# A change to a kernel

A Trainium2 kernel in raw Bass for eight cores. Each change is traced through the code before it is run; then its result is given, and at the end why.

## The inputs

The reference program's inputs, by name, type and shape, before any split over the cores:

~~~text
x: float32 [64, 128, 256]
ctx_1024: float32 [64, 128, 256]
L0_xattn_igate_w: float32 [8, 768]
L0_xattn_igate_b: float32 [8]
L0_xattn_fgate_w: float32 [8, 768]
L0_xattn_fgate_b: float32 [8]
L0_xattn_ln_scale: float32 [256]
L0_ffn_w1: float32 [1024, 256]
L0_ffn_conv_w: float32 [1024, 1, 3]
L0_ffn_conv_b: float32 [1024]
L0_ffn_w2: float32 [256, 1024]
~~~

## The kernel

This version passes the check below. Parts that the changes do not touch are left out, as marked.

~~~python
from contextlib import ExitStack
import concourse.bass as bass
from concourse import mybir
ALU = mybir.AluOpType
ACT = mybir.ActivationFunctionType
AX = mybir.AxisListType
F32 = mybir.dt.float32
BF16 = mybir.dt.bfloat16
F16 = mybir.dt.float16
P = 128
CORES = 8
HEADS = 8
MAGIC = 1.5 * 2.0 ** 23
MASKED = -1e30
LN_EPS = 1e-5
CELL_EPS = 1e-6
TINY = 1e-5
XSCALE = 1024.0
class Count:
    def __init__(self, sem):
        self.sem, self.n = sem, 0
    def inc(self, instruction):
        instruction.then_inc(self.sem, 1)
        self.n += 1
def build_program(nc, x, ctx_in, igate_w, igate_b, fgate_w, fgate_b, ln_scale, w1, conv_w, conv_b, w2, out):
    B, S, D = x.shape
    DH = D // HEADS
    HID = w1.shape[0]
    KC = D // P
    HC = HID // P
    SEQS = 4
    GROUPS = B // SEQS
    PAIRS = B // 2
    UNITS = 2 * PAIRS
    HALF = HEADS // 2
    ROWS = B * HEADS
    GATES = 2 * HEADS
    TOK = SEQS * S
    WIN = 3 * ROWS - HEADS
    CELL = DH + 1
    WN = HID * D // P
    RING = 4
    WARM = 5
    WARM_GATES = 16
    WARM_FFN = 8
    WARM_TAIL = 8
    WARM_CELL = 4
    UNPACKED = 2
    def slot(c):
        return c + (c >= 4) + (c >= 7)
    MAXIMA = ((slot(0), 3, slot(3) + 1), (slot(3) + 1, 6, slot(6) + 1), (slot(6) + 1, 7, HC + 2))
    assert S == P and DH == 32 and TOK == 512 and HC == 8 and 2 * ROWS == P
    with ExitStack() as stack:
        def sb(name, shape, dt):
            return stack.enter_context(nc.sbuf_tensor(name, shape, dt))
        def sem(name):
            return stack.enter_context(nc.semaphore(name))
        ident_f = sb("ident_f", [P, P], F32)
# ... lines 59 to 66 left out
        half_neg = sb("half_neg", [P, B], F32)
# ... lines 68 to 84 left out
        rs1 = sb("rs1", [P, B], F32)
        xn = sb("xn", [P, B, D], F32)
        qk = sb("qk", [P, B, 2 * KC, S], F32)
        q_heads = sb("q_heads", [P, RING, KC, HALF, S], F32)
        z = sb("z", [ROWS, S], F32)
        zmin = sb("zmin", [ROWS, S], F32)
        softp = sb("softp", [ROWS, S], F32)
# ... lines 92 to 95 left out
        floor_exp = sb("floor_exp", [ROWS, S], F32)
# ... lines 97 to 102 left out
        keys2 = sb("keys2", [2 * ROWS, B, S], BF16)
        rows2 = sb("rows2", [2 * ROWS, HEADS, S], BF16)
        floor_t = sb("floor_t", [P, B, HEADS], F32)
        decay = sb("decay", [P, 2, 2, HALF * S], F32)
        cmat = sb("cmat", [P, 2, 2, HALF, S], F32)
        rowabs = sb("rowabs", [P, HEADS], F32)
        norm = sb("norm", [P, HEADS], F32)
        rnorm = sb("rnorm", [P, HEADS], F32)
# ... lines 111 to 137 left out
        gate_raw = hid[0:GATES, 0, 0:2, :].rearrange("p c n -> p (c n)")[:, 0:3 * D]
        gate_qc = hid[0:GATES, 0, 2:3, :].rearrange("p c n -> p (c n)")
        bank = [stack.enter_context(nc.psum_tensor(f"bank{i}", [P, 512], F32)) for i in range(4)]
        b_hid = stack.enter_context(nc.psum_tensor("hidden", [P, 2, 512], F32))
        b_score = stack.enter_context(nc.psum_tensor("score", [P, 2, 512], F32))
        b_dec, b_gate, b_cell, b_tr = bank
        dec_bank = [b_dec[:], b_hid[:, 1, :]]
        qk_bank = [b_tr, b_dec, b_score[:, 0, :], b_score[:, 1, :]]
        b_out = [b_gate[:, 0:D], b_gate[:, D:2 * D], b_tr[:, 0:D], b_tr[:, D:2 * D]]
        hid_bank = [b_hid[:, 0, :], b_hid[:, 1, :], b_score[:, 0, :], b_score[:, 1, :]]
        gate_in = sem("gate_in")
        bias_in = sem("bias_in")
        small_in = sem("small_in")
# ... lines 151 to 154 left out
        idents = sem("idents")
# ... lines 156 to 162 left out
        w_factor = sem("w_factor")
        w_rounded = [sem("w1_rounded"), sem("w2_rounded")]
        w_cut = sem("w_cut")
        zeroed = sem("zeroed")
        selected = sem("selected")
        keys2_ready = sem("keys2_ready")
        keys_clear = sem("keys_clear")
        keys_landed = [sem(f"keys_landed{i}") for i in range(B)]
        q_ready = sem("q_ready")
        w1_q = sem("w1_q")
        w2_q = sem("w2_q")
        w_tr = sem("w_tr")
# ... lines 175 to 179 left out
        qk_ready = sem("qk_ready")
# ... lines 181 to 186 left out
        floor_tp = sem("floor_tp")
        floor_done = sem("floor_done")
# ... lines 189 to 192 left out
        decayed = sem("decayed")
        scores = sem("scores")
        cmat_ready = sem("cmat_ready")
        cell_psum = sem("cell_psum")
# ... lines 197 to 214 left out
        xt_ready = sem("xt_ready")
# ... lines 216 to 238 left out
        N_GATE, N_BIAS, N_SMALL = 2, 2, 3
        UNIT = ((True, 0), (True, 1), (False, 0), (False, 1), (True, 2), (True, 3), (False, 2), (False, 3))
        ORDER = ((0, 1, 2, 6, 7, 3, 4, 5), (1, 0, 3, 2, 5, 6, 7, 4))
        POOL_SCALES = ((0, 1, 2, 3, 4, 5), (0, 2, 4))
        DVE_SCALES = ((7, 6), (1, 3, 6, 5, 7))
        ACT_ROUNDS = ((0, 1, 2), (1, 0, 2, 6))
        DVE_ROUNDS = ((6, 7, 3, 4, 5), (3, 5, 7, 4))
        def step_of(lists, g, c):
            return sum(len(lists[k]) for k in range(g)) + lists[g].index(c) + 1
        POOL_RIGHT = ((0, 3), (0, 5), (0, 7), (1, 1), (1, 3), (1, 5), (1, 7))
        DVE_RIGHT = [(g, c) for g in range(GROUPS) for c in range(HC) if (g, c) not in POOL_RIGHT]
        POOL_CELLS = 5
        turn_bank = [b_tr, b_gate]
        @block.sync
        def _(sp):
            def load_x(g):
                mine = slice(g * SEQS, (g + 1) * SEQS)
                sp.dma_start(x_in[:, mine, :], x[mine].rearrange("b s d -> s b d")).then_inc(x_landed[g], 16)
            def load_context(g):
                mine = slice(g * SEQS, (g + 1) * SEQS)
                sp.dma_start(ctx_rows[:, mine, :], ctx_in[mine].rearrange("b s d -> s b d")).then_inc(ctx_landed[g], 16)
            load_x(0)
            load_context(0)
            load_x(1)
            load_context(1)
            sp.dma_start(w_raw[:, 0, :].rearrange("p (c d) -> p c d", c=HC),
                         w1.rearrange("(c p) d -> p c d", p=P)).then_inc(w1_in, 16)
            for c in range(KC):
                sp.dma_start(w_raw[:, 1, c * HID:(c + 1) * HID], w2[c * P:(c + 1) * P, :]).then_inc(w2_in[c], 16)
            sp.dma_start(ln_row[:], bass.AP(ln_scale.tensor, 0, [[0, P], [1, D]])).then_inc(small_in, 16)
            with nc.allow_non_contiguous_dma(reason="taps, once"):
                sp.dma_start(conv_raw[:], conv_w.rearrange("(c p) a k -> p c (a k)", p=P)).then_inc(small_in, 16)
                sp.dma_start(conv_bias[:], conv_b.rearrange("(c p) -> p c", p=P)).then_inc(small_in, 16)
            sp.wait_ge(keys_clear, 1)
            sp.wait_ge(parts_ready, 1)
            for i in range(UNPACKED, B):
                for k, part in enumerate((part0, part1, part2)):
                    sp.dma_start(keys2[k * HEADS:(k + 1) * HEADS, i, :],
                                 part[i * HEADS:(i + 1) * HEADS, :]).then_inc(keys_landed[i], 16)
            for p in range(PAIRS):
                sp.wait_ge(result, 2 * p + 2)
                sp.dma_start(out[2 * p:2 * p + 2].rearrange("b s d -> s b d"),
                             mid[:, 2 * p:2 * p + 2, :]).then_inc(stored, 16)
            sp.wait_ge(stored, 16 * PAIRS)
        @block.tensor
        def _(pe):
            def keep_warm(n, to=b_hid[:, 0, 0:P]):
                pe.wait_ge(idents, 1)
                for k in range(n):
                    pe.matmul(to, ident_f[:], ident_f[:], start=True, stop=True)
            def turn_gate_weights():
                pe.wait_ge(gate_q, 1)
                for c in range(2 * KC):
                    mm = pe.transpose(b_cell[:, c * GATES:(c + 1) * GATES], gate_qc[:, c * P:(c + 1) * P],
                                      ident_f[0:GATES, 0:GATES])
                mm.then_inc(gate_tr, 1)
            def turn_qk(u):
                to = qk_bank[u % 4]
                of_ctx, pair = UNIT[u]
                src = ctx_rows if of_ctx else xn
                if u >= 4:
                    pe.wait_ge(qk_ready, u - 3)
                if of_ctx:
                    pe.wait_ge(ctx_landed[2 * pair // SEQS], 16)
                else:
                    pe.wait_ge(normed1, 2 * pair + 2)
                for k in range(2):
                    for c in range(KC):
                        at = (k * KC + c) * S
                        mm = pe.transpose(to[:, at:at + S], src[:, 2 * pair + k, c * P:(c + 1) * P], ident_f[:])
                mm.then_inc(qk_psum, 1)
            def gate(u):
                if u == 0:
                    pe.wait_ge(gate_ev, 1)
                pe.wait_ge(qk_ready, u + 1)
                of_ctx, pair = UNIT[u]
                first = KC if of_ctx else 0
                for i in (2 * pair, 2 * pair + 1):
                    at = ROWS - HEADS - HEADS * i
                    for c in range(first, first + KC):
                        mm = pe.matmul(b_gate[:, 0:S], gate_wt[:, c, at:at + 2 * ROWS], qk[:, i, c, :],
                                       start=u == 0 and i == 2 * pair and c == first,
                                       stop=u == UNITS - 1 and i == 2 * pair + 1 and c == first + KC - 1)
                if u == UNITS - 1:
                    mm.then_inc(gates_psum, 1)
            def total_weights():
                pe.wait_ge(w_sum, 1)
                pe.matmul(b_tr[:, 0:2], ones_f[:], w_abs[:, 0:2], start=True, stop=False)
                for c in range(1, KC):
                    mm = pe.matmul(b_tr[:, 1:2], ones_f[:], w_abs[:, 1 + c:2 + c], start=False, stop=c == KC - 1)
                mm.then_inc(w_tot, 1)
            def turn_weights(w, n):
                pe.wait_ge(w1_q if w == 0 else w2_q, 1)
                if w:
                    pe.wait_ge(xt_ready, B)
                elif n:
                    pe.wait_ge(w_ev, 1)
                else:
                    pe.wait_ge(qk_ready, UNITS)
                dst = turn_bank[w * n][:].bitcast(F16)
                for k in range(8):
                    mm = pe.transpose(dst[:, k * P:(k + 1) * P], w_tern[:, w, (8 * n + k) * P:(8 * n + k + 1) * P],
                                      ident_h[:])
                mm.then_inc(w_tr, 1)
            def turn_floor():
                pe.wait_ge(floor_ready, 1)
                pe.transpose(b_gate[:, 2 * S:2 * S + ROWS], floor_exp[:], ident_f[0:ROWS, 0:ROWS]).then_inc(floor_tp, 1)
            def exponents(i, c):
                heads = slice(HALF * c, HALF * (c + 1))
                at = HEADS * i + HALF * c
                if i == 0 and c == 0:
                    pe.wait_ge(qk_ready, UNITS)
                    pe.wait_ge(masks, 1)
                if i:
                    pe.wait_ge(decayed, 2 * (i - 1) + c + 1)
                pe.matmul(dec_bank[c], ident_b[:], mask[:].rearrange("p j s -> p (j s)"), start=True, stop=False)
                if i == 0 and c == 0:
                    pe.wait_ge(selectors, 1)
                    pe.wait_ge(parts_ready, 1)
                if i < UNPACKED:
                    pe.matmul(dec_bank[c], keys01[:], row_of[:, at:at + HALF].unsqueeze(2).broadcast_to([P, HALF, S]),
                              start=False, stop=False)
                if i == 0:
                    pe.wait_ge(spread01, 2 * c + 2)
                pe.matmul(dec_bank[c], seq_of[:, i:i + 1].broadcast_to([P, S]),
                          rows01[:, heads, :].rearrange("p j s -> p (j s)"), start=False, stop=False)
                if i == 0:
                    pe.wait_ge(selected, 1)
                    pe.wait_ge(spread2, 1 + c)
                if c == 0 and i < UNPACKED:
                    pe.wait_ge(keys2_ready, i + 1)
                elif c == 0:
                    pe.wait_ge(keys_landed[i], 3 * 16)
                pe.matmul(dec_bank[c], keys2[:, i, :], rows2[:, heads, :].rearrange("p j s -> p (j s)"),
                          start=False, stop=True).then_inc(exponent, 1)
            def score(i, c):
                pe.wait_ge(q_ready, i + 1)
                if i:
                    pe.wait_ge(cmat_ready, 2 * (i - 1) + c + 1)
                pe.matmul(b_score[:, c, :], qk[:, i, KC + c, :], q_heads[:, i % RING, c].rearrange("p r s -> p (r s)"),
                          start=True, stop=True).then_inc(scores, 1)
            def values(i):
                if i % SEQS == 0:
                    pe.wait_ge(vals_ready, i // SEQS + 1)
                if i:
                    pe.wait_ge(cell_step, 4 * i)
                for h in range(HEADS):
                    if h % HALF == 0:
                        pe.wait_ge(cmat_ready, 2 * i + h // HALF + 1)
                    mm = pe.matmul(b_cell[:, CELL * h:CELL * (h + 1)], cmat[:, i % 2, h // HALF, h % HALF, :],
                                   vals[:, i, h, :], start=True, stop=True)
                mm.then_inc(cell_psum, 1)
            def turn_ffn_in(i):
                pe.wait_ge(low_ready, i + 1)
                if i >= 2:
                    pe.wait_ge(xt_ready, i - 1)
                elif i:
                    pe.wait_ge(floor_done, 1)
                else:
                    pe.wait_ge(w_ev, 2)
                dst = turn_bank[i % 2][:].bitcast(F16)
                for a in range(2):
                    for c in range(KC):
                        k = a * KC + c
                        mm = pe.transpose(dst[:, k * S:(k + 1) * S], halves[:, i, a, c * P:(c + 1) * P], ident_h[:])
                mm.then_inc(xt_psum, 1)
            def hidden(g, c):
                if c == 0:
                    pe.wait_ge(w_ev, 2)
                    pe.wait_ge(xt_ready, SEQS * g + SEQS)
                n = HC * g + c
                if n >= 4:
                    pe.wait_ge(conv_done[n % 2], (n - 4) // 2 + 1)
                elif n >= 2:
                    pe.wait_ge(cmat_ready, 2 * B)
                for k in range(2 * KC):
                    mm = pe.matmul(hid_bank[c % 4], w1t[:, k % KC, c * P:(c + 1) * P], xt[:, g, k, :],
                                   start=k == 0, stop=k == 2 * KC - 1)
                mm.then_inc(hid_psum, 1)
            def turn_max(g):
                pe.wait_ge(absmax, len(MAXIMA) * (g + 1))
                if g == 0:
                    pe.wait_ge(decayed, 2 * B)
                for i in range(SEQS):
                    mm = pe.transpose(b_dec[:, i * P:(i + 1) * P], hid[:, g, HC + 2, i * S:(i + 1) * S], ident_f[:])
                mm.then_inc(max_t, 1)
            def spread_scale(g):
# ... lines 426 to 430 left out
                for i in range(SEQS):
                    mm = pe.transpose(b_cell[:, i * S:(i + 1) * S], q4[:, i:i + 1].broadcast_to([P, P]), ident_f[:])
                mm.then_inc(scale_psum, 1)
            def ffn_out(g, k):
                c = ORDER[g][k]
                if k == 0 and g == 0:
                    pe.wait_ge(floor_done, 1)
                    pe.wait_ge(w_ev, 4)
                if c in ACT_ROUNDS[g]:
                    pe.wait_ge(act_rounded, step_of(ACT_ROUNDS, g, c))
                else:
                    pe.wait_ge(dve_rounded, step_of(DVE_ROUNDS, g, c))
                for i in range(SEQS):
                    if k == 0 and g and i % 2 == 0:
                        pe.wait_ge(result, SEQS * (g - 1) + i + 2)
                    mm = pe.matmul(b_out[i], hq[:, c, i * S:(i + 1) * S], w2t[:, c, :], start=k == 0 and i % 2 == 0,
                                   stop=k == HC - 1 and i % 2 == 1)
                    if k == HC - 1 and i % 2:
                        mm.then_inc(ffn_psum, 1)
# ... lines 450 to 464 left out
            turn_qk(7)
            gate(6)
            gate(7)
            score(0, 0)
            score(0, 1)
            keep_warm(WARM_GATES)
            turn_floor()
            for i in range(B):
                exponents(i, 0)
                if i:
                    score(i, 0)
                exponents(i, 1)
                if i:
                    score(i, 1)
                if i in (5, 6):
                    turn_weights(0, i - 5)
                if i:
                    values(i - 1)
                if i == 2:
                    total_weights()
                if i in (6, 7):
                    turn_ffn_in(i - 6)
            keep_warm(WARM_CELL)
            turn_ffn_in(2)
            turn_ffn_in(3)
            values(B - 1)
# ... lines 491 to 526 left out
        def _(act):
            def load_gates():
                act.dma_start(gate_raw[0:HEADS, :], igate_w).then_inc(gate_in, 16)
                act.dma_start(gate_raw[HEADS:GATES, :], fgate_w).then_inc(gate_in, 16)
                with nc.allow_non_contiguous_dma(reason="biases, once"):
                    for j, b in enumerate((igate_b, fgate_b)):
                        act.dma_start(gate_bias[j * ROWS:(j + 1) * ROWS, :],
                                      bass.AP(b.tensor, 0, [[0, B], [1, HEADS], [1, 1]])).then_inc(bias_in, 16)
            def copy_qk(u):
                of_ctx, k = UNIT[u]
                pair = slice(2 * k, 2 * k + 2)
                half = slice(KC, 2 * KC) if of_ctx else slice(0, KC)
                act.wait_ge(qk_psum, u + 1)
                act.activation(qk[:, pair, half, :], qk_bank[u % 4][:].rearrange("p (k c s) -> p k c s", k=2, c=KC),
                               ACT.Copy).then_inc(qk_ready, 1)
            def clear_heads():
                act.wait_ge(idents, 1)
                act.activation(q_heads[:, 0:RING // 2].rearrange("p k c r s -> p (k c r s)"),
                               half_neg[:, 0:1].broadcast_to([P, RING // 2 * KC * HALF * S]), ACT.Copy,
                               scale=0.0).then_inc(zeroed, 1)
            def fill_selectors():
                act.wait_ge(selectors, 1)
                act.activation(rows2[0:ROWS], head_of[0:ROWS].unsqueeze(2).broadcast_to([ROWS, HEADS, S]), ACT.Copy)
                act.activation(keys2[ROWS:], seq_of[ROWS:].unsqueeze(2).broadcast_to([ROWS, B, S]),
                               ACT.Copy).then_inc(selected, 1)
            def keys_last_part(i):
                if i == 0:
                    act.wait_ge(parts_ready, 1)
                act.activation(keys2[0:ROWS, i, :], part2[0:ROWS], ACT.Copy,
                               scale=seq_of_f[0:ROWS, i:i + 1]).then_inc(keys2_ready, 1)
            def spread_heads(i):
                act.wait_ge(qk_ready, UNIT.index((False, i // 2)) + 1)
                if i == 0:
                    act.wait_ge(zeroed, 2)
                if i >= RING:
                    act.wait_ge(scores, 2 * (i - RING) + 2)
                for r in range(HALF):
                    rows = slice(DH * r, DH * (r + 1))
                    ins = act.activation(q_heads[rows, i % RING, :, r, :], qk[rows, i, 0:KC, :], ACT.Copy)
                ins.then_inc(q_ready, 1)
            def log_sigmoid():
                act.wait_ge(z_ready, 1)
                act_step.inc(act.activation(softp[:], z[:], ACT.Abs))
                act.wait_ge(act_step.sem, act_step.n)
                act_step.inc(act.activation(softp[:], softp[:], ACT.Exp, scale=-1.0))
                act.wait_ge(act_step.sem, act_step.n)
                act.activation(softp[:], softp[:], ACT.Ln, bias=1.0).then_inc(softp_ready, 1)
            def floor_of():
                act.wait_ge(floor_in, 1)
                act.activation(floor_exp[:], floor_log[:], ACT.Exp).then_inc(floor_ready, 1)
            def copy_weights(w, n):
# ... lines 578 to 582 left out
                else:
                    to = w2t[:, :, n * P:(n + 1) * P]
                    src = src.rearrange("p (c h) -> p c h", c=HC)
                act.activation(to, src, ACT.Copy).then_inc(w_ev, 1)
            def round_weights():
                act.wait_ge(w_factor, 1)
                act.activation(w_raw[:, 1, :], w_raw[:, 1, :], ACT.Copy, bias=MAGIC,
                               scale=w_scale[:, 1:2]).then_inc(w_rounded[1], 1)
            def decays(i, c):
                act.wait_ge(exponent, 2 * i + c + 1)
                if i >= 2:
                    act.wait_ge(cmat_ready, 2 * (i - 2) + c + 1)
                act.activation(decay[:, i % 2, c, :], dec_bank[c], ACT.Exp).then_inc(decayed, 1)
            def quantise_mid(p):
                act.wait_ge(scale3, p + 1)
                for i in (2 * p, 2 * p + 1):
                    act.activation(xn[:, i, :], xn[:, i, :], ACT.Copy, bias=MAGIC, scale=q3[:, i:i + 1]).then_inc(magic3, 1)
            def high(i):
                act.wait_ge(deq_ready, i + 1)
                act.activation(halves[:, i, 0, :], xn[:, i, :], ACT.Copy).then_inc(high_ready, 1)
            def copy_xt(i):
                act.wait_ge(xt_psum, i + 1)
                act.activation(xt[:, i // SEQS, :, (i % SEQS) * S:(i % SEQS + 1) * S],
                               turn_bank[i % 2][:].bitcast(F16)[:, 0:2 * D].rearrange("p (c s) -> p c s", c=2 * KC),
                               ACT.Copy).then_inc(xt_ready, 1)
            def middle_tap(g, c):
                act.wait_ge(hid_psum, HC * g + c + 1)
                act.activation(hid[:, g, slot(c), :], hid_bank[c % 4], ACT.Identity, bias=conv_bias[:, c:c + 1],
                               scale=tap[:, c, 1:2]).then_inc(mid_tap, 1)
            def right_part(g, c):
                n = POOL_RIGHT.index((g, c))
                if n >= 2:
                    act.wait_ge(right_added, n - 1)
                act.activation(right[:, n % 2, :], hid_bank[c % 4], ACT.Copy, scale=tap[:, c, 2:3]).then_inc(right_ready, 1)
            def middle_taps(g, c):
                middle_tap(g, c)
                middle_tap(g, c + 1)
                if (g, c + 1) in POOL_RIGHT:
                    right_part(g, c + 1)
            def silu(g, c):
                act.wait_ge(conv_done[c % 2], (HC * g + c) // 2 + 1)
                act.activation(hid[:, g, slot(c), :], hid[:, g, slot(c), :], ACT.Silu).then_inc(silu_done, 1)
            def round_hidden(g, c):
# ... lines 626 to 634 left out
                act.wait_ge(act_step.sem, act_step.n)
                act.activation(hq[:, c, :], hid[:, g, slot(c), :], ACT.Copy, bias=-MAGIC).then_inc(act_rounded, 1)
            def copy_scale(g):
                act.wait_ge(scale_psum, g + 1)
                act.activation(q4_rows[:, g, :], b_cell[:], ACT.Copy).then_inc(scale_rows, 1)
            load_gates()
            act.preload_act_table_set("natural_log_exp_and_others")
            clear_heads()
            for u in range(UNITS):
                copy_qk(u)
            spread_heads(0)
            log_sigmoid()
            fill_selectors()
            floor_of()
            keys_last_part(0)
            spread_heads(1)
            for i in range(B):
                decays(i, 0)
                if i + 1 < UNPACKED:
# ... lines 654 to 657 left out
                    high(0)
                    high(1)
                decays(i, 1)
                if i + 2 < B:
                    spread_heads(i + 2)
                if i == 3:
                    round_weights()
                if i in (5, 6):
# ... lines 666 to 714 left out
        def _(pool):
            def step(ins):
                pool_step.inc(ins)
                pool.wait_ge(pool_step.sem, pool_step.n)
            def first_constants():
                for t, v in ((ident_f, 0.0), (ident_b, 0.0), (ident_h, 0.0), (half_neg, -0.5), (mask, 0.0),
                             (ones_f, 1.0)):
                    ins = pool.memset(t[:], v)
                step(ins)
                for t in (ident_f, ident_b, ident_h):
                    ins = pool.affine_select(out=t[:], in_=t[:], compare_op=ALU.not_equal, fill=1.0, base=0,
                                             pattern=[[-1, P]], channel_multiplier=1)
                ins.then_inc(idents, 1)
            def more_constants():
                pool.affine_select(out=mask[:], in_=mask[:], compare_op=ALU.is_ge, fill=MASKED, base=0,
                                   pattern=[[0, HALF], [1, P]], channel_multiplier=-1).then_inc(masks, 1)
                pool.memset(vals[:, :, :, DH:], 1.0)
            def clear_heads():
                pool.memset(q_heads[:, RING // 2:], 0.0).then_inc(zeroed, 1)
            def rstd(mv, ve, rs, lo, n):
                step(pool.tensor_scalar(ve[:, lo:lo + n], mv[:, lo:lo + n, 1], LN_EPS, 1.0, ALU.add, ALU.mult))
                return pool.tensor_tensor(rs[:, lo:lo + n], ve[:, lo:lo + n], half_neg[:, 0:n], ALU.pow)
            def rstd_x(g):
                pool.wait_ge(stats1, g + 1)
                rstd(mv1, ve1, rs1, SEQS * g, SEQS).then_inc(rstd1, 1)
            def copy_vals(g):
                pool.wait_ge(ctx_landed[g], 16)
                for i in range(SEQS * g, SEQS * g + SEQS):
                    ins = pool.tensor_copy(vals[:, i, :, 0:DH], ctx_rows[:, i, :].rearrange("p (h e) -> p h e", h=HEADS))
                ins.then_inc(vals_ready, 1)
# ... lines 745 to 759 left out
            def rstd_cell(i):
                pool.wait_ge(moments2, i + 1)
                rstd(mv2, ve2, rs2, i, 1).then_inc(rstd2, 1)
            def rstd_mid(p):
                pool.wait_ge(stats3, p + 1)
                rstd(mv3, ve3, rs3, 2 * p, 2).then_inc(rstd3, 1)
            def low(i):
                pool.wait_ge(high_ready, i + 1)
                pool.tensor_tensor(halves[:, i, 1, :], xn[:, i, :], halves[:, i, 0, :], ALU.subtract).then_inc(low_ready, 1)
            def add_right(g, c):
                n = POOL_RIGHT.index((g, c))
                t = hid[:, g, slot(c), :].rearrange("p (b s) -> p b s", b=SEQS)
                r = right[:, n % 2, :].rearrange("p (b s) -> p b s", b=SEQS)
                pool.wait_ge(right_ready, n + 1)
                pool.tensor_tensor(t[:, :, :S - 1], t[:, :, :S - 1], r[:, :, 1:], ALU.add).then_inc(right_added, 1)
            def scale_hidden(g, c):
                pool.wait_ge(scale_rows, g + 1)
                pool.tensor_tensor(hid[:, g, slot(c), :], hid[:, g, slot(c), :], q4_rows[:, g, :],
                                   ALU.mult).then_inc(pool_scaled, 1)
            first_constants()
            clear_heads()
            more_constants()
            rstd_x(0)
            rstd_x(1)
            copy_vals(0)
            copy_vals(1)
            pool.wait_ge(vals_ready, 2)
            pool.memset(keys2[0:ROWS, UNPACKED:], 0.0).then_inc(keys_clear, 1)
            rows_last_part()
            for i in range(POOL_CELLS):
# ... lines 790 to 818 left out
        def _(dve):
            def step(ins):
                dve_step.inc(ins)
                dve.wait_ge(dve_step.sem, dve_step.n)
            def clear():
                dve.memset(gate_wt[:], 0.0)
            def gate_weights():
                dve.wait_ge(gate_in, 16 * N_GATE)
                dve.tensor_copy(gate_qc[:, 0:D], gate_raw[:, 0:D])
                dve.tensor_tensor(gate_qc[:, D:2 * D], gate_raw[:, D:2 * D], gate_raw[:, 2 * D:],
                                  ALU.add).then_inc(gate_q, 1)
# ... lines 830 to 852 left out
            def norm_x(i):
                dve.wait_ge(rstd1, i // SEQS + 1)
                dve.tensor_scalar(xn[:, i, :], x_in[:, i, :], mv1[:, i, 0:1], rs1[:, i:i + 1],
                                  ALU.subtract, ALU.mult).then_inc(normed1, 1)
            def sum_weights(k):
                dve.wait_ge(w1_in if k == 0 else w2_in[k - 1], 16)
                raw = w_raw[:, 0, :] if k == 0 else w_raw[:, 1, (k - 1) * HID:k * HID]
                ins = dve.tensor_reduce(w_abs[:, k:k + 1], raw, AX.X, ALU.add, apply_absolute_value=True)
                if k == KC:
                    ins.then_inc(w_sum, 1)
            def weight_factors():
                dve.wait_ge(w_tot, 1)
                step(dve.tensor_scalar(w_mean[:], b_tr[:, 0:2], 1.0 / (HID * D), TINY, ALU.mult, ALU.max))
                dve.reciprocal(w_scale[:], w_mean[:]).then_inc(w_factor, 1)
                dve.wait_ge(small_in, 16 * N_SMALL)
                dve.tensor_scalar(tap[:], conv_raw[:], w_mean[:, 0:1], 1.0 / XSCALE, ALU.mult, ALU.mult)
            def round_weights():
                dve.wait_ge(w_factor, 1)
                dve.tensor_scalar(w_raw[:, 0, :], w_raw[:, 0, :], w_scale[:, 0:1], MAGIC, ALU.mult,
                                  ALU.add).then_inc(w_rounded[0], 1)
# ... lines 873 to 901 left out
            def floor_logs():
                dve.scalar_tensor_tensor(out=floor_log[:], in0=csum[:], scalar=-1.0, in1=mrow[:], op0=ALU.mult,
                                         op1=ALU.subtract).then_inc(floor_in, 1)
            def spread_parts(c):
                heads = slice(HALF * c, HALF * (c + 1))
                one = head_of[ROWS:, heads].unsqueeze(2).broadcast_to([ROWS, HALF, S])
                for k, part in enumerate((part0, part1)):
                    dve.tensor_tensor(rows01[k * ROWS:(k + 1) * ROWS, heads],
                                      part[ROWS:].unsqueeze(1).broadcast_to([ROWS, HALF, S]), one,
                                      ALU.mult).then_inc(spread01, 1)
            def floor_rows():
                dve.wait_ge(floor_tp, 1)
                dve.tensor_scalar(floor_t[:].rearrange("p b h -> p (b h)"), b_gate[:, 2 * S:2 * S + ROWS], CELL_EPS, None,
                                  ALU.add).then_inc(floor_done, 1)
            def weigh(i, c):
                dve.wait_ge(scores, 2 * i + c + 1)
                dve.wait_ge(decayed, 2 * i + c + 1)
                if i >= 2:
                    dve.wait_ge(cell_psum, i - 1)
                dve.scalar_tensor_tensor(out=cmat[:, i % 2, c],
                                         in0=b_score[:, c, :].rearrange("p (r s) -> p r s", r=HALF), scalar=DH ** -0.5,
                                         in1=decay[:, i % 2, c, :].rearrange("p (r s) -> p r s", r=HALF), op0=ALU.mult,
                                         op1=ALU.mult).then_inc(cmat_ready, 1)
            def cell_bank():
                return b_cell[:, 0:HEADS * CELL].rearrange("p (h e) -> p h e", h=HEADS)
            def row_sum(i):
                dve.wait_ge(cell_psum, i + 1)
                dve.tensor_reduce(rowabs[:], cell_bank()[:, :, DH:], AX.X, ALU.max,
                                  apply_absolute_value=True).then_inc(cell_step, 1)
            def normaliser(i):
                if i == 0:
                    dve.wait_ge(floor_done, 1)
                dve.wait_ge(cell_step, 4 * i + 1)
                dve.scalar_tensor_tensor(out=norm[:], in0=rowabs[:], scalar=CELL_EPS, in1=floor_t[:, i, :],
                                         op0=ALU.add, op1=ALU.max).then_inc(cell_step, 1)
            def inverse(i):
                dve.wait_ge(cell_step, 4 * i + 2)
                dve.reciprocal(rnorm[:], norm[:]).then_inc(cell_step, 1)
            def cell_rows(i):
                dve.wait_ge(cell_step, 4 * i + 3)
                if i >= RING:
                    dve.wait_ge(mid_ready, i - RING + 1)
                dve.tensor_tensor(hcell[:, i % RING, :].rearrange("p (h e) -> p h e", h=HEADS), cell_bank()[:, :, 0:DH],
                                  rnorm[:].unsqueeze(2).broadcast_to([P, HEADS, DH]), ALU.mult).then_inc(cell_step, 1)
            def cell_stats(i):
                dve.wait_ge(cell_step, 4 * i + 4)
                dve.bn_stats(st2[:, i, :], hcell[:, i % RING, :]).then_inc(cell_ready, 1)
            def cell_moments(i):
                dve.wait_ge(cell_ready, i + 1)
                dve.bn_aggr(mv2[:, i, :], st2[:, i, :]).then_inc(moments2, 1)
# ... lines 952 to 958 left out
            def finish_cell(i):
                dve.wait_ge(weighted, i + 1)
                dve.wait_ge(rstd2, i - POOL_CELLS + 1)
                dve.scalar_tensor_tensor(out=mid[:, i, :], in0=hcell[:, i % RING, :], scalar=rs2[:, i:i + 1],
                                         in1=x_in[:, i, :], op0=ALU.mult, op1=ALU.add).then_inc(mid_late, 1)
            def mid_stats(i):
                if i < POOL_CELLS:
                    dve.wait_ge(mid_ready, i + 1)
                else:
                    dve.wait_ge(mid_late, i - POOL_CELLS + 1)
                dve.bn_stats(st3[:, i, :], mid[:, i, :]).then_inc(rows3, 1)
            def mid_moments(p):
                dve.wait_ge(rows3, 2 * p + 2)
                for i in (2 * p, 2 * p + 1):
                    ins = dve.bn_aggr(mv3[:, i, :], st3[:, i, :])
                ins.then_inc(stats3, 1)
            def norm_mid(p):
                dve.wait_ge(rstd3, p + 1)
                for i in (2 * p, 2 * p + 1):
                    ins = dve.tensor_scalar(xn[:, i, :], mid[:, i, :], mv3[:, i, 0:1], rs3[:, i:i + 1],
                                            ALU.subtract, ALU.mult)
                ins.then_inc(normed3, 1)
            def max_mid(p):
                lo, hi = 2 * p, 2 * p + 2
                dve.wait_ge(normed3, p + 1)
                dve.tensor_reduce(mx3[:, lo:hi], xn[:, lo:hi, :], AX.X, ALU.max,
                                  apply_absolute_value=True).then_inc(mid_step, 1)
            def scale_mid(p, k):
                lo, hi = 2 * p, 2 * p + 2
                dve.wait_ge(mid_step, 3 * p + k + 1)
                if k == 0:
                    dve.tensor_scalar(deq3[:, lo:hi], mx3[:, lo:hi], TINY, XSCALE / 127.0, ALU.max,
                                      ALU.mult).then_inc(mid_step, 1)
                elif k == 1:
                    dve.reciprocal(inv3[:, lo:hi], deq3[:, lo:hi]).then_inc(mid_step, 1)
                else:
                    dve.tensor_scalar(q3[:, lo:hi], inv3[:, lo:hi], XSCALE, None, ALU.mult).then_inc(scale3, 1)
            def dequantise_mid(i):
                dve.wait_ge(magic3, i + 1)
                dve.tensor_scalar(xn[:, i, :], xn[:, i, :], -MAGIC, deq3[:, i:i + 1], ALU.add,
                                  ALU.mult).then_inc(deq_ready, 1)
# ... lines 1000 to 1009 left out
            def right_tap(g, c):
                h = hid_bank[c % 4].rearrange("p (b s) -> p b s", b=SEQS)
                t = hid[:, g, slot(c), :].rearrange("p (b s) -> p b s", b=SEQS)
                dve.wait_ge(left_done, DVE_RIGHT.index((g, c)) + 1)
                dve.scalar_tensor_tensor(out=t[:, :, :S - 1], in0=h[:, :, 1:], scalar=tap[:, c, 2:3],
                                         in1=t[:, :, :S - 1], op0=ALU.mult, op1=ALU.add).then_inc(conv_done[c % 2], 1)
# ... lines 1016 to 1031 left out
            def scale_hidden(g, c):
                dve.wait_ge(scale_rows, g + 1)
                dve.tensor_tensor(hid[:, g, slot(c), :], hid[:, g, slot(c), :], q4_rows[:, g, :],
                                   ALU.mult).then_inc(dve_scaled, 1)
# ... lines 1036 to 1046 left out
            def finish(g, i):
                n = SEQS * g + i
                dve.wait_ge(ffn_psum, n // 2 + 1)
                dve.scalar_tensor_tensor(out=mid[:, n, :], in0=b_out[i], scalar=out4[:, g, i:i + 1], in1=mid[:, n, :],
                                         op0=ALU.mult, op1=ALU.add).then_inc(result, 1)
# ... lines 1052 to 1068 left out
            for i in range(B):
# ... lines 1070 to 1080 left out
                    inverse(j)
                if quantised:
                    scale_mid((i - 5) // 2, 2)
                weigh(i, 0)
                if j >= 0:
                    cell_rows(j)
                if i >= 3:
                    mid_stats(i - 3)
                if j >= 0:
                    cell_stats(j)
                if i in (4, 6):
                    mid_moments((i - 4) // 2)
                weigh(i, 1)
                if j >= 0:
                    cell_moments(j)
                if i in (4, 6):
# ... lines 1097 to 1201 left out
def kernel(x, ctx_1024, L0_xattn_igate_w, L0_xattn_igate_b, L0_xattn_fgate_w, L0_xattn_fgate_b,
# ... lines 1203 to 1217 left out
    args = [nc.dram_tensor(name, a.shape, mybir.dt.from_np(a.dtype), kind="ExternalInput").ap()
            for name, a in maps[0].items()]
    result = nc.dram_tensor("out_0", maps[0]["in_x"].shape, F32, kind="ExternalOutput").ap()
# ... lines 1221 to 1224 left out
~~~

## The check

Each version is built for the chip and then run in the instruction-level simulator with its race detector on. The run must end, and the outputs must be finite and agree with the reference within bounds. A version can fail by a data race, a semaphore race, a deadlock, NaN or inf, wrong values, a read of memory that it has not written, or a refusal by the build. The simulator fills memory that was never written with NaN and refuses most reads of bytes that still belong to an earlier tile.

## Change 1, to the kernel above

~~~diff
--- before.py
+++ after.py
@@ -85,7 +85,6 @@
         rs1 = sb("rs1", [P, B], F32)
         xn = sb("xn", [P, B, D], F32)
         qk = sb("qk", [P, B, 2 * KC, S], F32)
-        q_heads = sb("q_heads", [P, RING, KC, HALF, S], F32)
         z = sb("z", [ROWS, S], F32)
         zmin = sb("zmin", [ROWS, S], F32)
         softp = sb("softp", [ROWS, S], F32)
@@ -103,8 +102,8 @@
         keys2 = sb("keys2", [2 * ROWS, B, S], BF16)
         rows2 = sb("rows2", [2 * ROWS, HEADS, S], BF16)
         floor_t = sb("floor_t", [P, B, HEADS], F32)
-        decay = sb("decay", [P, 2, 2, HALF * S], F32)
-        cmat = sb("cmat", [P, 2, 2, HALF, S], F32)
+        decay = sb("decay", [P, 2, HALF, KC, S], F32)
+        cmat = sb("cmat", [P, 2, HALF, KC, S], F32)
         rowabs = sb("rowabs", [P, HEADS], F32)
         norm = sb("norm", [P, HEADS], F32)
         rnorm = sb("rnorm", [P, HEADS], F32)
@@ -138,13 +137,12 @@
         gate_raw = hid[0:GATES, 0, 0:2, :].rearrange("p c n -> p (c n)")[:, 0:3 * D]
         gate_qc = hid[0:GATES, 0, 2:3, :].rearrange("p c n -> p (c n)")
         bank = [stack.enter_context(nc.psum_tensor(f"bank{i}", [P, 512], F32)) for i in range(4)]
-        b_hid = stack.enter_context(nc.psum_tensor("hidden", [P, 2, 512], F32))
-        b_score = stack.enter_context(nc.psum_tensor("score", [P, 2, 512], F32))
+        b_score = stack.enter_context(nc.psum_tensor("score", [P, HALF, 512], F32))
         b_dec, b_gate, b_cell, b_tr = bank
-        dec_bank = [b_dec[:], b_hid[:, 1, :]]
-        qk_bank = [b_tr, b_dec, b_score[:, 0, :], b_score[:, 1, :]]
+        dec_bank = [b_dec[:], b_gate[:]]
+        qk_bank = [b_tr, b_dec, b_score[:, 2, :], b_score[:, 3, :]]
         b_out = [b_gate[:, 0:D], b_gate[:, D:2 * D], b_tr[:, 0:D], b_tr[:, D:2 * D]]
-        hid_bank = [b_hid[:, 0, :], b_hid[:, 1, :], b_score[:, 0, :], b_score[:, 1, :]]
+        hid_bank = [b_score[:, r, :] for r in range(HALF)]
         gate_in = sem("gate_in")
         bias_in = sem("bias_in")
         small_in = sem("small_in")
@@ -163,12 +161,10 @@
         w_factor = sem("w_factor")
         w_rounded = [sem("w1_rounded"), sem("w2_rounded")]
         w_cut = sem("w_cut")
-        zeroed = sem("zeroed")
         selected = sem("selected")
         keys2_ready = sem("keys2_ready")
         keys_clear = sem("keys_clear")
         keys_landed = [sem(f"keys_landed{i}") for i in range(B)]
-        q_ready = sem("q_ready")
         w1_q = sem("w1_q")
         w2_q = sem("w2_q")
         w_tr = sem("w_tr")
@@ -249,6 +245,7 @@
         DVE_RIGHT = [(g, c) for g in range(GROUPS) for c in range(HC) if (g, c) not in POOL_RIGHT]
         POOL_CELLS = 5
         turn_bank = [b_tr, b_gate]
+        in_bank = [b_tr, b_tr, b_tr, b_gate, b_tr, b_gate, b_tr, b_gate]
         @block.sync
         def _(sp):
             def load_x(g):
@@ -282,7 +279,7 @@
             sp.wait_ge(stored, 16 * PAIRS)
         @block.tensor
         def _(pe):
-            def keep_warm(n, to=b_hid[:, 0, 0:P]):
+            def keep_warm(n, to=b_score[:, 0, 0:P]):
                 pe.wait_ge(idents, 1)
                 for k in range(n):
                     pe.matmul(to, ident_f[:], ident_f[:], start=True, stop=True)
@@ -323,6 +320,7 @@
                     mm.then_inc(gates_psum, 1)
             def total_weights():
                 pe.wait_ge(w_sum, 1)
+                pe.wait_ge(floor_done, 1)
                 pe.matmul(b_tr[:, 0:2], ones_f[:], w_abs[:, 0:2], start=True, stop=False)
                 for c in range(1, KC):
                     mm = pe.matmul(b_tr[:, 1:2], ones_f[:], w_abs[:, 1 + c:2 + c], start=False, stop=c == KC - 1)
@@ -334,7 +332,7 @@
                 elif n:
                     pe.wait_ge(w_ev, 1)
                 else:
-                    pe.wait_ge(qk_ready, UNITS)
+                    pe.wait_ge(w_factor, 1)
                 dst = turn_bank[w * n][:].bitcast(F16)
                 for k in range(8):
                     mm = pe.transpose(dst[:, k * P:(k + 1) * P], w_tern[:, w, (8 * n + k) * P:(8 * n + k + 1) * P],
@@ -342,7 +340,7 @@
                 mm.then_inc(w_tr, 1)
             def turn_floor():
                 pe.wait_ge(floor_ready, 1)
-                pe.transpose(b_gate[:, 2 * S:2 * S + ROWS], floor_exp[:], ident_f[0:ROWS, 0:ROWS]).then_inc(floor_tp, 1)
+                pe.transpose(b_tr[:, 0:ROWS], floor_exp[:], ident_f[0:ROWS, 0:ROWS]).then_inc(floor_tp, 1)
             def exponents(i, c):
                 heads = slice(HALF * c, HALF * (c + 1))
                 at = HEADS * i + HALF * c
@@ -371,32 +369,38 @@
                     pe.wait_ge(keys_landed[i], 3 * 16)
                 pe.matmul(dec_bank[c], keys2[:, i, :], rows2[:, heads, :].rearrange("p j s -> p (j s)"),
                           start=False, stop=True).then_inc(exponent, 1)
-            def score(i, c):
-                pe.wait_ge(q_ready, i + 1)
+            def score(i):
                 if i:
-                    pe.wait_ge(cmat_ready, 2 * (i - 1) + c + 1)
-                pe.matmul(b_score[:, c, :], qk[:, i, KC + c, :], q_heads[:, i % RING, c].rearrange("p r s -> p (r s)"),
-                          start=True, stop=True).then_inc(scores, 1)
+                    pe.wait_ge(cmat_ready, i)
+                else:
+                    pe.wait_ge(qk_ready, UNITS)
+                for c in range(KC):
+                    for r in range(HALF):
+                        rows = slice(DH * r, DH * (r + 1))
+                        mm = pe.matmul(b_score[:, r, c * S:(c + 1) * S], qk[rows, i, KC + c, :], qk[rows, i, c, :],
+                                       start=True, stop=True)
+                mm.then_inc(scores, 1)
             def values(i):
                 if i % SEQS == 0:
                     pe.wait_ge(vals_ready, i // SEQS + 1)
                 if i:
                     pe.wait_ge(cell_step, 4 * i)
+                pe.wait_ge(cmat_ready, i + 1)
                 for h in range(HEADS):
-                    if h % HALF == 0:
-                        pe.wait_ge(cmat_ready, 2 * i + h // HALF + 1)
-                    mm = pe.matmul(b_cell[:, CELL * h:CELL * (h + 1)], cmat[:, i % 2, h // HALF, h % HALF, :],
+                    mm = pe.matmul(b_cell[:, CELL * h:CELL * (h + 1)], cmat[:, i % 2, h % HALF, h // HALF, :],
                                    vals[:, i, h, :], start=True, stop=True)
                 mm.then_inc(cell_psum, 1)
             def turn_ffn_in(i):
                 pe.wait_ge(low_ready, i + 1)
-                if i >= 2:
+                if i >= 4:
                     pe.wait_ge(xt_ready, i - 1)
+                elif i == 3:
+                    pe.wait_ge(decayed, 2 * B)
                 elif i:
-                    pe.wait_ge(floor_done, 1)
+                    pe.wait_ge(xt_ready, i)
                 else:
                     pe.wait_ge(w_ev, 2)
-                dst = turn_bank[i % 2][:].bitcast(F16)
+                dst = in_bank[i][:].bitcast(F16)
                 for a in range(2):
                     for c in range(KC):
                         k = a * KC + c
@@ -409,8 +413,8 @@
                 n = HC * g + c
                 if n >= 4:
                     pe.wait_ge(conv_done[n % 2], (n - 4) // 2 + 1)
-                elif n >= 2:
-                    pe.wait_ge(cmat_ready, 2 * B)
+                else:
+                    pe.wait_ge(cmat_ready, B)
                 for k in range(2 * KC):
                     mm = pe.matmul(hid_bank[c % 4], w1t[:, k % KC, c * P:(c + 1) * P], xt[:, g, k, :],
                                    start=k == 0, stop=k == 2 * KC - 1)
@@ -434,7 +438,6 @@
             def ffn_out(g, k):
                 c = ORDER[g][k]
                 if k == 0 and g == 0:
-                    pe.wait_ge(floor_done, 1)
                     pe.wait_ge(w_ev, 4)
                 if c in ACT_ROUNDS[g]:
                     pe.wait_ge(act_rounded, step_of(ACT_ROUNDS, g, c))
@@ -465,17 +468,14 @@
             turn_qk(7)
             gate(6)
             gate(7)
-            score(0, 0)
-            score(0, 1)
-            keep_warm(WARM_GATES)
+            score(0)
+            keep_warm(WARM_GATES, b_dec[:, 0:P])
             turn_floor()
             for i in range(B):
                 exponents(i, 0)
                 if i:
-                    score(i, 0)
+                    score(i)
                 exponents(i, 1)
-                if i:
-                    score(i, 1)
                 if i in (5, 6):
                     turn_weights(0, i - 5)
                 if i:
@@ -539,11 +539,6 @@
                 act.wait_ge(qk_psum, u + 1)
                 act.activation(qk[:, pair, half, :], qk_bank[u % 4][:].rearrange("p (k c s) -> p k c s", k=2, c=KC),
                                ACT.Copy).then_inc(qk_ready, 1)
-            def clear_heads():
-                act.wait_ge(idents, 1)
-                act.activation(q_heads[:, 0:RING // 2].rearrange("p k c r s -> p (k c r s)"),
-                               half_neg[:, 0:1].broadcast_to([P, RING // 2 * KC * HALF * S]), ACT.Copy,
-                               scale=0.0).then_inc(zeroed, 1)
             def fill_selectors():
                 act.wait_ge(selectors, 1)
                 act.activation(rows2[0:ROWS], head_of[0:ROWS].unsqueeze(2).broadcast_to([ROWS, HEADS, S]), ACT.Copy)
@@ -554,16 +549,6 @@
                     act.wait_ge(parts_ready, 1)
                 act.activation(keys2[0:ROWS, i, :], part2[0:ROWS], ACT.Copy,
                                scale=seq_of_f[0:ROWS, i:i + 1]).then_inc(keys2_ready, 1)
-            def spread_heads(i):
-                act.wait_ge(qk_ready, UNIT.index((False, i // 2)) + 1)
-                if i == 0:
-                    act.wait_ge(zeroed, 2)
-                if i >= RING:
-                    act.wait_ge(scores, 2 * (i - RING) + 2)
-                for r in range(HALF):
-                    rows = slice(DH * r, DH * (r + 1))
-                    ins = act.activation(q_heads[rows, i % RING, :, r, :], qk[rows, i, 0:KC, :], ACT.Copy)
-                ins.then_inc(q_ready, 1)
             def log_sigmoid():
                 act.wait_ge(z_ready, 1)
                 act_step.inc(act.activation(softp[:], z[:], ACT.Abs))
@@ -591,8 +576,8 @@
             def decays(i, c):
                 act.wait_ge(exponent, 2 * i + c + 1)
                 if i >= 2:
-                    act.wait_ge(cmat_ready, 2 * (i - 2) + c + 1)
-                act.activation(decay[:, i % 2, c, :], dec_bank[c], ACT.Exp).then_inc(decayed, 1)
+                    act.wait_ge(cmat_ready, i - 1)
+                act.activation(decay[:, i % 2, :, c, :], dec_bank[c].rearrange("p (r s) -> p r s", r=HALF), ACT.Exp).then_inc(decayed, 1)
             def quantise_mid(p):
                 act.wait_ge(scale3, p + 1)
                 for i in (2 * p, 2 * p + 1):
@@ -603,7 +588,7 @@
             def copy_xt(i):
                 act.wait_ge(xt_psum, i + 1)
                 act.activation(xt[:, i // SEQS, :, (i % SEQS) * S:(i % SEQS + 1) * S],
-                               turn_bank[i % 2][:].bitcast(F16)[:, 0:2 * D].rearrange("p (c s) -> p c s", c=2 * KC),
+                               in_bank[i][:].bitcast(F16)[:, 0:2 * D].rearrange("p (c s) -> p c s", c=2 * KC),
                                ACT.Copy).then_inc(xt_ready, 1)
             def middle_tap(g, c):
                 act.wait_ge(hid_psum, HC * g + c + 1)
@@ -639,15 +624,12 @@
                 act.activation(q4_rows[:, g, :], b_cell[:], ACT.Copy).then_inc(scale_rows, 1)
             load_gates()
             act.preload_act_table_set("natural_log_exp_and_others")
-            clear_heads()
             for u in range(UNITS):
                 copy_qk(u)
-            spread_heads(0)
             log_sigmoid()
             fill_selectors()
             floor_of()
             keys_last_part(0)
-            spread_heads(1)
             for i in range(B):
                 decays(i, 0)
                 if i + 1 < UNPACKED:
@@ -658,8 +640,6 @@
                     high(0)
                     high(1)
                 decays(i, 1)
-                if i + 2 < B:
-                    spread_heads(i + 2)
                 if i == 3:
                     round_weights()
                 if i in (5, 6):
@@ -729,8 +709,6 @@
                 pool.affine_select(out=mask[:], in_=mask[:], compare_op=ALU.is_ge, fill=MASKED, base=0,
                                    pattern=[[0, HALF], [1, P]], channel_multiplier=-1).then_inc(masks, 1)
                 pool.memset(vals[:, :, :, DH:], 1.0)
-            def clear_heads():
-                pool.memset(q_heads[:, RING // 2:], 0.0).then_inc(zeroed, 1)
             def rstd(mv, ve, rs, lo, n):
                 step(pool.tensor_scalar(ve[:, lo:lo + n], mv[:, lo:lo + n, 1], LN_EPS, 1.0, ALU.add, ALU.mult))
                 return pool.tensor_tensor(rs[:, lo:lo + n], ve[:, lo:lo + n], half_neg[:, 0:n], ALU.pow)
@@ -777,7 +755,6 @@
                 pool.tensor_tensor(hid[:, g, slot(c), :], hid[:, g, slot(c), :], q4_rows[:, g, :],
                                    ALU.mult).then_inc(pool_scaled, 1)
             first_constants()
-            clear_heads()
             more_constants()
             rstd_x(0)
             rstd_x(1)
@@ -911,16 +888,16 @@
                                       ALU.mult).then_inc(spread01, 1)
             def floor_rows():
                 dve.wait_ge(floor_tp, 1)
-                dve.tensor_scalar(floor_t[:].rearrange("p b h -> p (b h)"), b_gate[:, 2 * S:2 * S + ROWS], CELL_EPS, None,
+                dve.tensor_scalar(floor_t[:].rearrange("p b h -> p (b h)"), b_tr[:, 0:ROWS], CELL_EPS, None,
                                   ALU.add).then_inc(floor_done, 1)
-            def weigh(i, c):
-                dve.wait_ge(scores, 2 * i + c + 1)
-                dve.wait_ge(decayed, 2 * i + c + 1)
+            def weigh(i):
+                dve.wait_ge(scores, i + 1)
+                dve.wait_ge(decayed, 2 * i + 2)
                 if i >= 2:
                     dve.wait_ge(cell_psum, i - 1)
-                dve.scalar_tensor_tensor(out=cmat[:, i % 2, c],
-                                         in0=b_score[:, c, :].rearrange("p (r s) -> p r s", r=HALF), scalar=DH ** -0.5,
-                                         in1=decay[:, i % 2, c, :].rearrange("p (r s) -> p r s", r=HALF), op0=ALU.mult,
+                dve.scalar_tensor_tensor(out=cmat[:, i % 2].rearrange("p r c s -> p r (c s)"),
+                                         in0=b_score[:, :, 0:KC * S], scalar=DH ** -0.5,
+                                         in1=decay[:, i % 2].rearrange("p r c s -> p r (c s)"), op0=ALU.mult,
                                          op1=ALU.mult).then_inc(cmat_ready, 1)
             def cell_bank():
                 return b_cell[:, 0:HEADS * CELL].rearrange("p (h e) -> p h e", h=HEADS)
@@ -1081,16 +1058,15 @@
                     inverse(j)
                 if quantised:
                     scale_mid((i - 5) // 2, 2)
-                weigh(i, 0)
                 if j >= 0:
                     cell_rows(j)
+                weigh(i)
                 if i >= 3:
                     mid_stats(i - 3)
                 if j >= 0:
                     cell_stats(j)
                 if i in (4, 6):
                     mid_moments((i - 4) // 2)
-                weigh(i, 1)
                 if j >= 0:
                     cell_moments(j)
                 if i in (4, 6):
~~~

### Trace

1. The hunks in order.
   - `q_heads` (SBUF) is removed. `decay` and `cmat` become `[P, 2, HALF, KC, S]`, with the same bytes.
   - `b_hid` goes and `b_score` grows to four banks. `dec_bank[1]` becomes `b_gate`, `qk_bank[2:4]` become score banks 2 and 3, and `hid_bank` becomes the four score banks.
   - Semaphores `zeroed` and `q_ready` go. `in_bank` is added.
   - The `keep_warm` default target becomes `b_score[:, 0, 0:P]`.
   - `total_weights` waits `floor_done`; `turn_weights(0, 0)` waits `w_factor`; `turn_floor` writes `b_tr`.
   - `score(i)` becomes eight K=32 matmuls. `values`, `turn_ffn_in`, `hidden` and `ffn_out` get other waits.
   - The PE main loop calls `score(i)` once, and the keep-warm before `turn_floor` goes to `b_dec`.
   - ACT loses `clear_heads` and `spread_heads`; `decays` and `copy_xt` are reindexed. Pool loses `clear_heads`.
   - DVE: `floor_rows` reads `b_tr`, `weigh(i)` is one instruction, and `cell_rows` moves before it.

2. Space and shapes. PSUM holds four `bank` tensors plus 4 x 2 KiB of score, exactly eight banks. SBUF shrinks by `q_heads`. `weigh` takes `b_score[:, :, 0:KC * S]` of shape `[P, 4, 256]`, `decay[:, i % 2]` as `[P, 4, 256]`, and writes `cmat` in that shape. Only one tensor input is PSUM, which the Trainium skill's PSUM page allows. Closed.

3. Does `score` put the right head in the right place? Head h has c = h // 4 and r = h % 4, in partitions 32r to 32r+31 of chunk c. The matmul contracts those rows and writes bank r, columns 128c. `decays` writes `decay[:, i % 2, :, c, :]` from a bank ordered (r, s), and `values` reads `cmat[:, i % 2, h % HALF, h // HALF, :]`. The layouts agree.

4. Do different row tiles share a bank? The PSUM page warns that two row tiles writing one bank collide. Row tile r writes only `b_score[:, r, ...]`, so each has its own bank. The second chunk's `start=True` clears bits and not data, and nothing accumulates. Closed.

5. Bank `b_gate` as `dec_bank[1]`. The gate sums there are read for `z`. `exponents(0, 1)` follows `exponents(0, 0)` on PE, which waits `parts_ready`, produced downstream of `z`. The code of `gate_z` is left out, but that chain is the data flow. The floor transpose has moved to `b_tr`, whose unit 4 was copied before `score(0)` passes `pe.wait_ge(qk_ready, UNITS)`. Closed.

6. Bank `b_tr`. Floor: `floor_done`, then `total_weights` writes; `w_factor` comes after the read, because `step` waits before the reciprocal; then `turn_weights(0, 0)`, with `w_ev` 1 before the second. `turn_ffn_in(0)` waits `w_ev` 2; items 1 and 2 wait `xt_ready` 1 and 2. Item 3 uses `b_gate` after `decayed` 16. Item 4 waits `xt_ready` 3, the copy of item 2; item 5 waits 4, the copy of item 3. `ffn_out(0, 0)` drops `floor_done`, which is already implied by `total_weights`. Closed.

7. Can the loop stall? At i=1, `score(1)` waits `cmat_ready` 1, from `weigh(0)`, which needs `scores` 1 and `decayed` 2, both from earlier PE work. At i=5, `score(5)` needs `weigh(4)`, which needs `cell_psum` 3 from `values(2)`, issued at PE trip 3. Moving `cell_rows(j)` ahead of `weigh(i)`: with the calls keyed on j trailing i, it needs `cell_psum` j+1. For j = i-1 that is `values(i-1)`, which needs `weigh(i-1)` and not `weigh(i)`. At i=7 the same holds. The definition of j is left out. No cycle on the printed lines.

8. Reuse of `b_score` inside the loop: `score(i)` overwrites only after `cmat_ready` i, the completion of `weigh(i-1)`. `hidden` for n < 4 waits `cmat_ready` 8. `decay[:, i % 2]` waits `cmat_ready` i-1, which is `weigh(i-2)`. These close.

9. Now every `keep_warm` with the default target, which is score bank 0. Early calls (partly left out) precede `score(0)`; `qk_bank` does not use bank 0. The call after `score(0)` was redirected to `b_dec`, so `score(0)` is safe from it until `weigh(0)`. One printed call was not redirected. After the loop PE runs `keep_warm(WARM_CELL)`, four matmuls into `b_score[:, 0, 0:P]`. Formerly that was bank 0 of `b_hid`, unused by the scores.

10. Is `weigh(7)` complete by then? PE at i=7: `exponents(7, 0)`, `score(7)` (waits `cmat_ready` 7, so `weigh(6)`), `exponents(7, 1)`, `values(6)` with `pe.wait_ge(cmat_ready, i + 1)` = 7 and `cell_step` 24, then `turn_ffn_in(1)` with `low_ready` 2 and `xt_ready` 1. `keep_warm` itself waits only `idents`. `cmat_ready` 8 is first awaited in `values(7)` or `hidden`, both later.

11. Could `low_ready` 2 or `xt_ready` 1 imply `weigh(7)`? `turn_ffn_in(0)` runs at PE trip 6, before `score(7)`, so `high(0)` and the adjacent `high(1)` must come on ACT before anything that needs trip 7, or PE would already hang. They sit between `decays(i, 0)` and `decays(i, 1)`, so i is at most 6, and the second dequantisation must precede `weigh(6)`. `low_ready` 2 is thus independent of `weigh(7)`. `copy_xt(0)` waits `xt_psum` 1 alone. Its place on ACT is left out. If it follows `decays(7, 1)`, it can run while `weigh(7)` does, in parallel on two engines. No printed ACT wait reaches `cmat_ready` 8.

12. Consequence: DVE's `weigh(7)` reads bank 0, columns 0 to 255, over all partitions. PE writes columns 0 to 127 of the same bank and partitions with no wait between. The PSUM page calls any overlap of TensorE write and VectorE access on one bank and quadrant a collision. If the write wins, the scores of head 0 in sequence 7 become identity products. This is followed to the failure.

13. Weighing. The layouts, row tiles, `b_tr` chain and `b_gate` reuse hold. The remaining fault is the unredirected `keep_warm(WARM_CELL)` against `weigh(7)`, unordered on the printed lines. A race detector should report it before any value comparison; wrong values are the second possibility. The forecast is a data race on score bank 0.

Verdict before the run: it fails with a data race (chance of passing: 7 in 100).

### Result

The version failed with a data race.

~~~text
PsumBankConflict: PSUM bank conflict (core 0): PE WRITE(score) and the earlier DVE READ(score) both use PSUM bank 4, partitions 0-31, and nothing orders them: the earlier instruction is DVE instruction #131 and engine PE is only synchronized with DVE instructions through #130.
Prior Instruction I-1453 : DVE TensorScalarPtr wait:S[cell_psum]>=6 out=[dt.float32@cmat_set+1024:[[2048, 128], [1, 1024]]] in=[dt.float32@score_set:[[2048, 128], [512, 4], [1, 256]], 0.1767766952966369, dt.float32@decay_set+1024:[[2048, 128], [1, 1024]]] op0=AluOpType.mult reverse0=False op1=AluOpType.mult reverse1=False apply_transpose=False is_tensor_scalar_addr=False is_scalar_tensor_tensor=True is_tensor_tensor_scan=False negate_second_output=False  update:S[cmat_ready]++1
Current Instruction I-472 :  PE Matmult wait:S[idents]>=1 out=[dt.float32@score_set:[[2048, 128], [1, 128]]] in=[dt.float32@ident_f_set:[[128, 128], [1, 128]], dt.float32@ident_f_set:[[128, 128], [1, 128]]] start_tensor_calc=True stop_tensor_calc=True tile_size=(128, 128) tile_position=(0, 0) 
~~~

## Trying a fix

Steps 9 to 12 found it: I-472 is the first matmul of `keep_warm(WARM_CELL)` and I-1453 is `weigh(7)`, DVE #131. All four score banks feed `weigh(7)`, so the repair uses `b_dec` once `decays(7, 0)` has read it: `decayed` 15.

~~~diff
--- before.py
+++ after.py
@@ -485,5 +485,6 @@
                 if i in (6, 7):
                     turn_ffn_in(i - 6)
-            keep_warm(WARM_CELL)
+            pe.wait_ge(decayed, 2 * B - 1)
+            keep_warm(WARM_CELL, b_dec[:, 0:P])
             turn_ffn_in(2)
             turn_ffn_in(3)
~~~

`decays(7, 0)` is the last reader of `b_dec` before `turn_max(0)`, so the four matmuls meet no reader. The wait should not stall: I-1453 itself required `decayed` 16 and was issued before I-472. Later default calls use score bank 0, which was hidden bank 0 before in the same role, and likely follow `values(7)`. The rest of the FFN stage has not yet been run with its new banks, which is the main risk. Chance of passing: 88 in 100.

The patched version passed the check.

The patched version passed, which confirms that `keep_warm(WARM_CELL, b_dec[:, 0:P])` after `decayed` 15 is ordered and lets the run end; it was not run on a chip. The patch cures the fault and keeps the whole regrouping. The forecast guessed, with "likely", at where the left-out default calls stand; the pass raised nothing against them.

## Why change 1 failed

The rule is in the message and on the Trainium skill's PSUM page: two engines on one bank and quadrant must be ordered, whatever columns they touch. Before the change no wait was needed here, because the default target was `b_hid` bank 0, which the scores never used.

A chip would be harmed when the two overlap (not run): the page says `PSUM_COLLISION` and wrong read data, and a warm-up write landing first would replace head 0's scores.

The trace in hindsight. Steps 9 to 12 decided it, and they hold: the call that was not redirected, the last `cmat_ready` count reached before it, and the read of bank 0.

Step 5 leaned on the left-out `gate_z`, step 7 on the unprinted definition of `j`, step 9 on early calls partly left out, and step 11 on the unprinted place of `copy_xt(0)`. The failing run settles step 11's doubt: PE was synchronised only through #130, so neither `low_ready` nor `xt_ready` carried `weigh(7)`. The patched version, which keeps the rest of the regrouping, raised nothing on the layouts and bank reuse of steps 3 to 8 in simulation. No second fault showed.

To carry over. When a change moves the default target of a helper such as a warm-up matmul into a PSUM bank with live data, list every call that still uses the default. Show for each that it overwrites nothing still to be read, and that a wait, its own or an earlier one on its engine, covers the last earlier access to that bank by another engine.
